# A change to a kernel

A Trainium2 kernel in Tile for eight cores. Each change is traced through the code before it is run; then its result is given, and at the end why.

## The inputs

From the reference program:

~~~python
kernel_name = 'mk_prb_d1_jaxref_r8_2a11e2'
_drawn_inputs = setup_float32
def setup_float32(seed: int=0):
    np.random.seed(seed)
    _w = jnp.asarray
    def _L0_attn_setup():
        import jax, jax.numpy as jnp
        import numpy as np
        NUM_HEADS = 16
        def _rope_tables(seq_len, head_dim, dtype):
            pos = jnp.arange(seq_len, dtype=jnp.float32)
            inv = jnp.power(10000.0, -2.0 * jnp.arange(head_dim // 2, dtype=jnp.float32) / head_dim)
            ang = pos[:, None] * inv[None, :]
            cos = jnp.repeat(jnp.cos(ang), 2, axis=-1).astype(dtype)
            sin = jnp.repeat(jnp.sin(ang), 2, axis=-1).astype(dtype)
            return (cos[None, None], sin[None, None])
        def _rotate_half_interleaved(x):
            x2 = jnp.stack([-x[..., 1::2], x[..., ::2]], axis=-1)
            return x2.reshape(x.shape)
        key = jax.random.key(0)
        k0, k1, k2, k3 = jax.random.split(key, 4)
        B, N, C = (2, 256, 128)
        s = 1.0 / np.sqrt(C)
        return {'x': jax.random.normal(k0, (B, N, C), dtype=jnp.float32), 'Wq': jax.random.normal(k1, (C, C), dtype=jnp.float32) * s, 'Wk': jax.random.normal(k2, (C, C), dtype=jnp.float32) * s, 'Wv': jax.random.normal(k3, (C, C), dtype=jnp.float32) * s}
    _L0_attn_in = _L0_attn_setup()
    def _L0_ffn_setup():
        import jax, jax.numpy as jnp
        import numpy as np
        B, S, E, H, NE, TOP_K = (4, 256, 128, 256, 8, 2)
        key = jax.random.key(0)
        ks = jax.random.split(key, 5)
        s = 0.02
        return {'x': jax.random.normal(ks[0], (B, S, E), jnp.float32), 'w1': jax.random.normal(ks[1], (NE, E, H), jnp.float32) * s, 'b1': jnp.zeros((NE, H), jnp.float32), 'w2': jax.random.normal(ks[2], (NE, H, H), jnp.float32) * s, 'b2': jnp.zeros((NE, H), jnp.float32), 'w3': jax.random.normal(ks[3], (NE, H, E), jnp.float32) * s, 'b3': jnp.zeros((NE, E), jnp.float32), 'gate_w': jax.random.normal(ks[4], (E, NE), jnp.float32) * s, 'gate_b': jnp.zeros((NE,), jnp.float32)}
    _L0_ffn_in = _L0_ffn_setup()
    _d = {'L0_attn_x': _L0_attn_in['x'], 'L0_attn_Wq': _L0_attn_in['Wq'], 'L0_attn_Wk': _L0_attn_in['Wk'], 'L0_attn_Wv': _L0_attn_in['Wv'], 'L0_ffn_w1': _L0_ffn_in['w1'], 'L0_ffn_b1': _L0_ffn_in['b1'], 'L0_ffn_w2': _L0_ffn_in['w2'], 'L0_ffn_b2': _L0_ffn_in['b2'], 'L0_ffn_w3': _L0_ffn_in['w3'], 'L0_ffn_b3': _L0_ffn_in['b3'], 'L0_ffn_gate_w': _L0_ffn_in['gate_w'], 'L0_ffn_gate_b': _L0_ffn_in['gate_b']}
    _x0 = _d['L0_attn_x']
    _d['L0_attn_x'] = jax.random.normal(jax.random.fold_in(jax.random.key(0), 1), (4, 1024, 128), dtype=_x0.dtype)
    del _x0
    return _d
def setup_float32(seed=0):
    import zlib
    import numpy as np
    out = dict(_drawn_inputs(seed))
    spreads = {'L0_ffn_b1': (0.0, 0.8),
     'L0_ffn_b2': (0.0, 0.8),
     'L0_ffn_b3': (0.0, 0.333),
     'L0_ffn_gate_b': (0.0, 0.47)}
    factors = {'L0_ffn_w1': 8.0, 'L0_ffn_w2': 8.0, 'L0_ffn_w3': 8.0, 'L0_ffn_gate_w': 2.893}
    for name, (base, spread) in spreads.items():
        noise = np.random.default_rng([zlib.crc32(name.encode()), seed]).standard_normal(out[name].shape)
        drawn = base * np.exp(spread * noise) if base else spread * noise
        out[name] = jnp.asarray(drawn.astype(out[name].dtype))
    for name, factor in factors.items():
        out[name] = (out[name] * factor).astype(out[name].dtype)
    return out
def setup_inputs():
    return {k: jnp.asarray(v).astype(jnp.bfloat16) for k, v in setup_float32(0).items()}
~~~

## The kernel

This version passes the check below.

~~~python
import contextlib
import numpy as np
import ml_dtypes
from concourse import mybir
import concourse.bass as bass
ACTF = mybir.ActivationFunctionType
ALU = mybir.AluOpType
AX = mybir.AxisListType
F32 = mybir.dt.float32
BF = mybir.dt.bfloat16
XA = (("core_a", "core_b"), None, None)
NH, D, C, NE, HID = 16, 8, 128, 8, 256
BS, NB = 64, 24
LIMIT = 64.0
NS = BS * NB
HS = NS // 2
I32 = mybir.dt.int32
I16 = mybir.dt.int16
def input_shard_spec():
    return {"L0_attn_x": XA}
def _consts():
    bf = ml_dtypes.bfloat16
    inv = np.power(10000.0, -2.0 * np.arange(4, dtype=np.float32) / 8).astype(np.float32)
    freq = inv[(np.arange(128) % 8) // 2]
    tab = np.zeros((128, 2, 2, 512), np.float32)
    col = np.arange(512)
    tok = (col % 128) * 4 + col // 128
    for h in range(2):
        ang = ((h * 512 + tok).astype(np.float32)[None, :] * freq[:, None]).astype(np.float32)
        tab[:, 0, h] = np.cos(ang)
        tab[:, 1, h] = np.sin(ang)
    ident = np.eye(128, dtype=np.float32)
    mask = np.zeros((128, 4), np.float32)
    mask[np.arange(128), (np.arange(128) % 32) // 8] = 1.0
    cb = np.zeros((128, 544), np.float32)
    cb[np.arange(128), 528 + np.arange(128) // 8] = 1.0
    cb[:, 0:128] = ident
    cb[:, 128:256] = np.arange(128)[:, None] < np.arange(128)[None, :]
    e = np.arange(8)
    cb[0:8, 256:264] = BS * (e[:, None] < e[None, :])
    cb[0:8, 264:272] = e[:, None] <= e[None, :]
    for g in range(4):
        cb[0:8, 272 + 32 * g:280 + 32 * g] = BS * (e[:, None] < e[None, :])
        cb[0:8, 400 + 32 * g:408 + 32 * g] = BS * (e[:, None] <= e[None, :])
    return tab.astype(bf), cb.astype(bf), mask
def kernel(tc, ins, outs):
    with contextlib.ExitStack() as ctx:
        _body(ctx, tc, ins, outs)
def _body(ctx, tc, ins, outs):
    nc = tc.nc
    tab_np, idb_np, mask_np = _consts()
    tab_d = nc.inline_tensor(tab_np, name="rope_tab")
    idb_d = nc.inline_tensor(idb_np, name="ident_bf")
    mask_d = nc.inline_tensor(mask_np, name="mask_f32")
    x = ins["L0_attn_x"]
    out = outs[0]
    wp = ctx.enter_context(tc.sbuf_pool(name="w", bufs=1))
    sp = ctx.enter_context(tc.sbuf_pool(name="s", bufs=2))
    fin = wp.tile([128, 4, C], BF, name="fin")
    ov = out[:, :, :].rearrange("b (h p i) c -> p (b h) i c", h=2, i=4)
    def exchange(i0, i1):
        n = i1 - i0
        every = wp.tile([128, 8, n * C], BF, name=f"every{i0}")
        with tc.collective(replica_groups=[list(range(8))], shared_outs=[every[:]], sems=1) as cc:
            (recv,) = cc.sems
            cc.remote_dma_broadcast_einops(every[:], fin[:, i0:i1, :].rearrange("p i c -> p (i c)"), remote_sem=recv, repeat="R p f -> S p R f")
            cc.wait_inc(recv, 16, acquire=[every[:]])
        nc.sync.dma_start(out=ov[:, :, i0:i1, :].rearrange("p r i c -> p r (i c)"), in_=every[:])
    ET = mybir.EngineType
    with contextlib.ExitStack() as c2:
        c2.enter_context(tc.manual_schedule(engines={ET.PE, ET.Activation, ET.DVE, ET.Pool}))
        _compute(c2, tc, ins, x, wp, sp, fin, tab_d, idb_d, mask_d, exchange)
def _compute(ctx, tc, ins, x, wp, sp, fin, tab_d, idb_d, mask_d, exchange):
    nc = tc.nc
    V, A, T, G = nc.vector, nc.scalar, nc.tensor, nc.gpsimd
    pp = ctx.enter_context(tc.psum_pool(name="ps", bufs=1))
    turn = [0]
    def ptile(shape, dt, bank, name):
        return pp.tile(shape, dt, offset=2048 * bank, bufs=1, name=name)
    def mtile(shape, dt, name):
        return ptile(shape, dt, 7, name)
    def next_bank():
        turn[0] ^= 3
        return turn[0] ^ 3
    def stile(name):
        return ptile([128, 3, 512], F32, next_bank(), name)
    xin = wp.tile([128, 2, 4, C], BF, name="xin")
    wqkv = wp.tile([128, 3, C], BF, name="wqkv")
    cb = wp.tile([128, 544], BF, name="cb")
    idb, tri, tri8 = cb[:, 0:128], cb[:, 128:256], cb[0:8, 256:272]
    tab = wp.tile([128, 2, 2, 512], BF, name="tab")
    mask = wp.tile([128, 4], F32, name="mask")
    wall = wp.tile([128, NE, 1024], BF, name="wall")
    gw = wp.tile([128, NE], BF, name="gw")
    b12 = wp.tile([128, 2, HID], BF, name="b12")
    gb = wp.tile([128, NE], BF, name="gb")
    b3 = wp.tile([NE, C], BF, name="b3")
    nc.sync.dma_start(out=xin[:], in_=x[0, :, :].rearrange("(h p i) c -> p h i c", h=2, i=4))
    half_a = A.partition_id() % 2
    nc.sync.dma_start(out=cb[:], in_=idb_d[:, :])
    for k, n in enumerate(("L0_attn_Wq", "L0_attn_Wk", "L0_attn_Wv")):
        nc.sync.dma_start(out=wqkv[:, k, :], in_=ins[n][:, :])
    nc.sync.dma_start(out=tab[:], in_=tab_d[:, :, :, :])
    G.dma_start(out=mask[:], in_=mask_d[:, :])
    half_v = V.partition_id() % 2
    G.dma_start(out=gw[:], in_=ins["L0_ffn_gate_w"][:, :])
    G.dma_start(out=gb[:], in_=ins["L0_ffn_gate_b"][None, :].to_broadcast([128, NE]))
    G.dma_start(out=b3[:], in_=ins["L0_ffn_b3"][:, :])
    nc.sync.dma_start(out=wall[:, :, 0:256], in_=ins["L0_ffn_w1"][:, :, :].rearrange("e c h -> c e h"))
    for k in range(2):
        nc.sync.dma_start(out=wall[:, :, 256 + k * 256:512 + k * 256], in_=ins["L0_ffn_w2"][:, k * 128:(k + 1) * 128, :].rearrange("e h m -> h e m"))
    for k in range(2):
        nc.sync.dma_start(out=wall[:, :, 768 + k * 128:896 + k * 128], in_=ins["L0_ffn_w3"][:, k * 128:(k + 1) * 128, :].rearrange("e h c -> h e c"))
    ones = wp.tile([128, 128], BF, name="ones")
    eps = wp.tile([128, 1], F32, name="eps")
    zr = wp.tile([128, 512], BF, name="zr")
    V.memset(zr[:], 0.0)
    def keep_warm(out, widths, start):
        for n in widths:
            T.matmul(out[:, 0:n], lhsT=zr[:, 0:128], rhs=zr[:, 0:n], start=start, stop=start, skip_group_check=True)
    dm = ptile([128, 512], F32, 5, "dm")
    keep_warm(dm, [512] * 5, True)
    warm = wp.tile([128, 1], F32, name="warm")
    V.memset(eps[:], 1e-5)
    V.memset(warm[:], 1.0)
    V.memset(ones[:], 1.0)
    A.activation(warm[:], warm[:], ACTF.Sqrt)
    vaug = wp.tile([128, 8, NH, 32], BF, name="vaug")
    io8 = wp.tile([128, NE], F32, name="io8")
    G.memset(vaug[:].bitcast(mybir.dt.uint32), 0)
    V.memset(b12[:], 0.0)
    for g in range(4):
        for l, n in enumerate(("L0_ffn_b1", "L0_ffn_b2")):
            nc.sync.dma_start(out=b12[32 * g:32 * g + NE, l, :], in_=ins[n][:, :])
    xnT = wp.tile([128, 1024], BF, name="xnT")
    xo = wp.tile([128, 4, C], BF, name="xo")
    st = [wp.tile([128, 4, 6], F32, name=f"st{h}") for h in range(2)]
    mv = [wp.tile([128, 4, 2], F32, name=f"mv{h}") for h in range(2)]
    sd = wp.tile([128, 4], F32, name="sd")
    rs = [wp.tile([128, 4], F32, name=f"rs{h}") for h in range(2)]
    nm = [wp.tile([128, 4], F32, name=f"nm{h}") for h in range(2)]
    xn = [wp.tile([128, 4, C], BF, name=f"xn{h}") for h in range(2)]
    def half(h, v):
        return xin[:, bass.ds(v if h == 0 else 1 - v, 1), :, :].rearrange("p o i c -> p (o i) c")
    def ln_stats(h, i):
        V.bn_stats(out=st[h][:, i, :], in_=half(h, half_v)[:, i, :])
    def ln_aggr(h):
        for i in range(4):
            V.bn_aggr(out=mv[h][:, i, :], in_=st[h][:, i, :])
    def ln_shift(h):
        V.scalar_tensor_tensor(out=nm[h][:], in0=mv[h][:, :, 0], scalar=-1.0, in1=rs[h][:], op0=ALU.mult, op1=ALU.mult)
    def ln_apply(h, i, eng):
        if eng is A:
            A.activation(xn[h][:, i, :], xo[:, i, :], ACTF.Identity, scale=rs[h][:, i:i + 1], bias=nm[h][:, i:i + 1])
        else:
            src = xo[:, i, :] if h == 0 else half(1, half_v)[:, i, :]
            eng.tensor_scalar(out=xn[h][:, i, :], in0=src, scalar1=rs[h][:, i:i + 1], scalar2=nm[h][:, i:i + 1], op0=ALU.mult, op1=ALU.add)
    wps = mtile([128, 3, C], BF, "wps")
    for k in range(3):
        T.transpose(wps[:, k, :], wqkv[:, k, :], idb)
    keep_warm(dm, [512] * 2, True)
    wt = wp.tile([128, 3, C], BF, name="wt")
    wr = wp.tile([128, 2, C // 2, 2], BF, name="wr")
    for i in range(4):
        ln_stats(0, i)
    A.activation(xo[:], half(0, half_a), ACTF.Copy)
    ln_aggr(0)
    A.activation(sd[:], mv[0][:, :, 1], ACTF.Sqrt, bias=eps[:])
    A.activation(wt[:], wps[:], ACTF.Copy)
    wtp = wt[:, 0:2, :].rearrange("p k (j t) -> p k j t", t=2)
    G.tensor_scalar(out=wr[:, :, :, 0], in0=wtp[:, :, :, 1], scalar1=-1.0, scalar2=None, op0=ALU.mult)
    G.tensor_copy(wr[:, :, :, 1], wtp[:, :, :, 0])
    wrf = wr[:].rearrange("p k j t -> p k (j t)")
    G.memset(vaug[:, :, :, D:D + 1], 1.0)
    mhalf = wp.tile([128, 4], F32, name="mhalf")
    G.memset(mhalf[:], -0.5)
    eul = wp.tile([128, 4, NE + 2], F32, name="eul")
    G.memset(eul[:], float(np.e))
    G.iota(io8[:], pattern=[[1, NE]], base=0, channel_multiplier=0, allow_small_or_imprecise_dtypes=True)
    ioS = wp.tile([128, NS], I16, name="ioS")
    G.iota(ioS[:], pattern=[[1, NS]], base=0, channel_multiplier=0, allow_small_or_imprecise_dtypes=True)
    ioB = wp.tile([1, NB], F32, name="ioB")
    G.iota(ioB[:], pattern=[[1, NB]], base=0, channel_multiplier=0, allow_small_or_imprecise_dtypes=True)
    ln_stats(1, 0)
    ln_stats(1, 1)
    V.reciprocal(rs[0][:], sd[:])
    ln_shift(0)
    tps = [ptile([128, 256], BF, 6, "tpa"), mtile([128, 256], BF, "tpb")]
    for i in (0, 2, 1, 3):
        ln_apply(0, i, V if i % 2 == 0 else A)
    ln_stats(1, 2)
    for i in range(4):
        T.transpose(tps[i // 2][:, (i % 2) * 128:(i % 2 + 1) * 128], xn[0][:, i, :], idb)
    V.tensor_copy(xnT[:, 0:256], tps[0][:])
    A.activation(xnT[:, 256:512], tps[1][:], ACTF.Copy)
    ln_stats(1, 3)
    ln_aggr(1)
    A.activation(warm[:], warm[:], ACTF.Exp)
    ve = wp.tile([128, 4], F32, name="ve")
    G.tensor_scalar(out=ve[:], in0=mv[1][:, :, 1], scalar1=1e-5, scalar2=None, op0=ALU.add)
    G.tensor_tensor(out=rs[1][:], in0=ve[:], in1=mhalf[:], op=ALU.pow)
    qT = wp.tile([128, 512], BF, name="qT")
    kT = wp.tile([128, 1024], BF, name="kT")
    qm = wp.tile([128, 4, 512], BF, name="qm")
    def tabs(h, c0, n):
        return tab[:, :, bass.ds(half_v if h == 0 else 1 - half_v, 1), c0:c0 + n].rearrange("p a o t -> p (a o) t")
    def qmask(h, eng, c0=0, c1=512):
        eng.tensor_scalar(out=qm[:, h, c0:c1], in0=qT[:, c0:c1], scalar1=mask[:, h:h + 1], scalar2=None, op0=ALU.mult)
    def proj(k, c0, c1, bank):
        u = ptile([128, 2, c1 - c0], F32, bank, "u%d" % bank)
        for a, w in ((0, wt), (1, wrf)):
            T.matmul(u[:, a, :], lhsT=w[:, k, :], rhs=xnT[:, c0:c1], start=(a == 0), stop=(a == 1), skip_group_check=True)
        return u
    def vproj(q, vp):
        for t in range(4):
            kt = 4 * q + t
            T.matmul(vp[:, t, :], lhsT=xnT[:, kt * 128:(kt + 1) * 128], rhs=wt[:, 2, :], start=(t == 0), stop=(t == 3), skip_group_check=True)
    def rope(u, dst, c0, c1):
        n = c1 - c0
        r = sp.tile([128, 2, 256], BF, name="rt")
        V.tensor_tensor(out=r[:, :, 0:n], in0=u[:], in1=tabs(0, c0, n), op=ALU.mult)
        return lambda: V.tensor_tensor(out=dst[:, c0:c1], in0=r[:, 0, 0:n], in1=r[:, 1, 0:n], op=ALU.add)
    uq0 = proj(0, 0, 256, 0)
    uk0 = proj(1, 0, 128, 1)
    uq1 = proj(0, 256, 512, 3)
    vp = mtile([128, 4, C], F32, "vp")
    vproj(0, vp)
    A.activation(vaug[:, 0:4, :, 0:D], vp[:].rearrange("p t (h d) -> p t h d", d=D), ACTF.Copy)
    tpx = ptile([128, 512], BF, 6, "tpx")
    for i in range(4):
        T.transpose(tpx[:, i * 128:(i + 1) * 128], xo[:, i, :], idb)
    xT = wp.tile([128, 512], BF, name="xT")
    qadd = rope(uq0, qT, 0, 256)
    kadd = rope(uk0, kT, 0, 128)
    qadd()
    kadd()
    qmask(0, V, 0, 256)
    qadd = rope(uq1, qT, 256, 512)
    qadd()
    qmask(0, V, 256, 512)
    dm2 = ptile([128, 512], F32, 5, "dm1")
    for j in range(1, 4):
        qmask(j, G)
    lgr = wp.tile([128, 5, NE], F32, name="lgr")
    QA = 384
    slots = {}
    def at(n):
        def deco(f):
            slots.setdefault(n, []).append(f)
            return f
        return deco
    rk = wp.tile([128, 2, 512], BF, name="rk")
    @at(-2)
    def _():
        gps = ptile([128, 5, NE], F32, 6, "gps")
        for i in range(4):
            T.matmul(gps[:, i, :], lhsT=xT[:, i * 128:(i + 1) * 128], rhs=gw[:], start=(i == 0), stop=False, skip_group_check=True)
        T.matmul(gps[:, 4, :], lhsT=ones[:], rhs=gw[:], start=False, stop=True, skip_group_check=True)
        V.tensor_copy(lgr[:], gps[:])
    @at(-1)
    def _():
        tp = mtile([128, 512], BF, "tp1")
        for i in range(4):
            T.transpose(tp[:, i * 128:(i + 1) * 128], xn[1][:, i, :], idb)
        V.tensor_copy(xnT[:, 512:1024], tp[:])
    @at(1)
    def _():
        kps = []
        for a in range(2):
            kps.append(ptile([128, 512], F32, 7 - a, "kp"))
            T.matmul(kps[a][:], lhsT=(wt, wrf)[a][:, 1, :], rhs=xnT[:, 512:1024], start=True, stop=True)
        for a in range(2):
            V.tensor_tensor(out=rk[:, a, :], in0=kps[a][:], in1=tabs(1, 0, 512)[:, a, :], op=ALU.mult)
        V.tensor_tensor(out=kT[:, 512:1024], in0=rk[:, 0, :], in1=rk[:, 1, :], op=ALU.add)
    @at(3)
    def _():
        vp = mtile([128, 4, C], F32, "vp1")
        vproj(1, vp)
        V.tensor_copy(vaug[:, 4:8, :, 0:D], vp[:].rearrange("p t (h d) -> p t h d", d=D))
    def bc(ap, n):
        return ap.rearrange("p (i o) -> p i o", o=1).to_broadcast([128, 4, n])
    def be(ap):
        return ap.rearrange("p (o e) -> p o e", o=1).to_broadcast([128, 4, NE])
    lg = wp.tile([128, 4, NE], F32, name="lg")
    gt = wp.tile([128, 4, NE], F32, name="gt")
    oh = wp.tile([128, 2, 4, NE], F32, name="oh")
    m8 = wp.tile([128, 4, 8], F32, name="m8")
    i8 = wp.tile([128, 4, 8], mybir.dt.uint32, name="i8")
    i8f = wp.tile([128, 4, 2], F32, name="i8f")
    gx = wp.tile([128, 4, NE + 2], F32, name="gx")
    mb = wp.tile([128, 4, NE], BF, name="mb")
    mpre = wp.tile([128, 5, NE], BF, name="mpre")
    @at(1)
    def _():
        V.tensor_tensor(out=gt[:], in0=be(lgr[:, 4, :]), in1=bc(mv[0][:, :, 0], NE), op=ALU.mult)
        V.tensor_tensor(out=gt[:], in0=lgr[:, 0:4, :], in1=gt[:], op=ALU.subtract)
        V.tensor_tensor(out=gt[:], in0=gt[:], in1=bc(rs[0][:], NE), op=ALU.mult)
        V.tensor_tensor(out=lg[:], in0=gt[:], in1=be(gb[:]), op=ALU.add)
    @at(1)
    def _():
        for i in range(4):
            V.max(out=m8[:, i, :], in_=lg[:, i, :])
        for i in range(4):
            V.max_index(out=i8[:, i, :], in_max=m8[:, i, :], in_values=lg[:, i, :])
        V.tensor_copy(i8f[:], i8[:, :, 0:2])
    @at(2)
    def _():
        for k in range(2):
            V.tensor_tensor(out=oh[:, k], in0=be(io8[:]), in1=i8f[:, :, k:k + 1].to_broadcast([128, 4, NE]), op=ALU.is_equal)
        V.tensor_tensor(out=mb[:], in0=oh[:, 0], in1=oh[:, 1], op=ALU.add)
        V.memset(mpre[:, 0, :], 0.0)
        for i in range(4):
            V.tensor_tensor(out=mpre[:, i + 1, :], in0=mpre[:, i, :], in1=mb[:, i, :], op=ALU.add)
    @at(12)
    def _():
        V.tensor_tensor(out=gx[:, :, 0:NE], in0=lg[:], in1=m8[:, :, 0:1].to_broadcast([128, 4, NE]), op=ALU.subtract)
        V.tensor_tensor(out=gx[:, :, NE:NE + 2], in0=m8[:, :, 0:2], in1=m8[:, :, 0:1].to_broadcast([128, 4, 2]), op=ALU.subtract)
        G.tensor_tensor(out=gx[:], in0=eul[:], in1=gx[:], op=ALU.pow)
    rk8 = wp.tile([128, 4, NE], F32, name="rk8")
    nbf = wp.tile([NE, 1], BF, name="nbf")
    nbb = wp.tile([NE, 128], BF, name="nbb")
    @at(5)
    def _():
        rp = mtile([128, 40], F32, "rp")
        T.matmul(rp[:, 0:32], lhsT=tri, rhs=mb[:].rearrange("p i e -> p (i e)"), start=True, stop=False, skip_group_check=True)
        T.matmul(rp[:, 0:32], lhsT=ones[:], rhs=mpre[:, 0:4, :].rearrange("p i e -> p (i e)"), start=False, stop=False, skip_group_check=True)
        T.matmul(rp[0:NE, 32:33], lhsT=mpre[:, 4, :], rhs=ones[:, 0:1], start=False, stop=True, skip_group_check=True)
        ni = wp.tile([NE, 1], I32, name="ni")
        V.tensor_scalar(out=ni[:], in0=rp[0:NE, 32:33], scalar1=float(BS - 1), scalar2=None, op0=ALU.add)
        V.tensor_scalar(out=ni[:], in0=ni[:], scalar1=6, scalar2=None, op0=ALU.logical_shift_right)
        V.tensor_copy(nbf[:], ni[:])
        V.tensor_copy(nbb[:], nbf[:].to_broadcast([NE, 128]))
        V.tensor_copy(rk8[:], rp[:, 0:32].rearrange("p (i e) -> p i e", e=NE))
    posf = wp.tile([128, 2, 4], F32, name="posf")
    posi = wp.tile([128, 2, 4], I32, name="posi")
    eoh = wp.tile([128, NS], BF, name="eoh")
    ebi = wp.tile([1, NB], I32, name="ebi")
    bcol = wp.tile([128, 2], F32, name="bcol")
    br = wp.tile([128, 16], F32, name="br")
    bhi = wp.tile([128, 1], F32, name="bhi")
    pool_oh = {(c, i): wp.tile([128, 512], BF, name=f"poh{c}{i}") for c, i in ((1, 3), (2, 0), (2, 1), (2, 2), (2, 3))}
    @at(6)
    def _():
        bp = mtile([128, 18], F32, "bp")
        T.matmul(bp[:, 0:16], lhsT=nbb[:], rhs=tri8, start=True, stop=False, skip_group_check=True)
        T.matmul(bp[:, 16:17], lhsT=cb[0:8, 272:400], rhs=nbf[:], start=False, stop=False, skip_group_check=True)
        T.matmul(bp[:, 17:18], lhsT=cb[0:8, 400:528], rhs=nbf[:], start=False, stop=True, skip_group_check=True)
        V.tensor_copy(br[:], bp[:, 0:16])
        V.tensor_copy(bcol[:], bp[:, 16:18])
        V.tensor_scalar(out=bhi[:], in0=bp[:, 17:18], scalar1=-1.0, scalar2=None, op0=ALU.add)
        eb = wp.tile([1, NB, NE], F32, name="eb")
        V.tensor_tensor(out=eb[:], in0=br[0:1, 8:16].rearrange("p (o e) -> p o e", o=1).to_broadcast([1, NB, NE]), in1=ioB[:].rearrange("p (b o) -> p b o", o=1).to_broadcast([1, NB, NE]), op=ALU.is_le)
        ebs = wp.tile([1, NB], F32, name="ebs")
        V.reduce_sum(out=ebs[:], in_=eb[:], axis=AX.X)
        V.tensor_scalar(out=ebi[:], in0=ebs[:], scalar1=float(NE - 1), scalar2=None, op0=ALU.min)
    wblk = wp.tile([128, NB, 1024], BF, name="wblk")
    nrm = wp.tile([NH, 4], F32, name="nrm")
    sqs = wp.tile([128, 3, 512], BF, name="sqs")
    flag = wp.tile([128, 1], I32, name="flag")
    attF = wp.tile([128, 4, C], F32, name="attF")
    G.memset(attF[:], 0.0)
    for c in range(3):
        src = qT[:] if c == 0 else kT[:, (c - 1) * 512:c * 512]
        @at(3 + c)
        def _(c=c, src=src):
            G.tensor_tensor(out=sqs[:, c, :], in0=src, in1=src, op=ALU.mult)
    nmx = wp.tile([128, 2, NH], BF, name="nmx")
    @at(34)
    def _():
        np_ = mtile([128, 12, NH], F32, "np")
        for c in range(12):
            T.matmul(np_[:, c, :], lhsT=sqs[:, c // 4, (c % 4) * 128:(c % 4 + 1) * 128], rhs=cb[:, 528:544], start=(c == 0), stop=(c == 11), skip_group_check=True)
        for a, c0, c1 in ((0, 0, 4), (1, 4, 12)):
            V.reduce_max(out=nmx[:, a, :], in_=np_[:, c0:c1, :].rearrange("p c h -> p h c"), axis=AX.X)
    @at(35)
    def _():
        nt = mtile([NH, 2, 128], BF, "nt")
        for a in range(2):
            T.transpose(nt[:, a, :], nmx[:, a, :], idb)
        V.reduce_max(out=nrm[:, 0:2], in_=nt[:], axis=AX.X)
        V.tensor_tensor(out=nrm[:, 3:4], in0=nrm[:, 0:1], in1=nrm[:, 1:2], op=ALU.mult)
        nb = wp.tile([NH, 1], BF, name="nb")
        V.tensor_scalar(out=nb[:], in0=nrm[:, 3:4], scalar1=LIMIT ** 2 * D, scalar2=None, op0=ALU.is_gt)
        V.tensor_copy(ovr[:], nb[:].to_broadcast([NH, 128]))
    ovr = wp.tile([NH, 128], BF, name="ovr")
    @at(37)
    def _():
        fp = mtile([128, 1], F32, "fp")
        T.matmul(fp[:], lhsT=ovr[:], rhs=ones[0:NH, 0:1], start=True, stop=True)
        V.tensor_scalar(out=flag[:], in0=fp[:], scalar1=0.5, scalar2=None, op0=ALU.is_gt)
        V.tensor_scalar(out=nf[:], in0=fp[:], scalar1=0.5, scalar2=None, op0=ALU.is_le)
        V.tensor_scalar(out=qm[:, 2:4, QA:], in0=qm[:, 2:4, QA:], scalar1=nf[:], scalar2=None, op0=ALU.mult)
    nf = wp.tile([128, 1], F32, name="nf")
    def guarded():
        ET = mybir.EngineType
        _, (fv,) = nc.values_load_multi_w_load_instructions(flag[0:1, 0:1], engines=[ET.PE, ET.Activation, ET.DVE, ET.Pool, ET.SP], min_val=0, max_val=1, skip_runtime_bounds_check_because="the result of a comparison")
        with tc.If(fv != 0, preferred_fallthrough_block=False):
            with tc.For_i(0, NH) as h:
                qh = sp.tile([128, 512], BF, name="f_q", bufs=1)
                V.tensor_tensor(out=qh[:], in0=qT[:], in1=cb[:, bass.ds(h + 528, 1)].to_broadcast([128, 512]), op=ALU.mult)
                with tc.For_i(0, 4) as i:
                    mx = sp.tile([128, 4], F32, name="f_mx")
                    for c in range(2):
                        S = mtile([128, 512], F32, "f_s")
                        T.matmul(S[:], lhsT=qh[:, bass.ds(i * 128, 128)], rhs=kT[:, c * 512:(c + 1) * 512], start=True, stop=True)
                        V.reduce_max(out=mx[:, c:c + 1], in_=S[:], axis=AX.X)
                    V.tensor_tensor(out=mx[:, 2:3], in0=mx[:, 0:1], in1=mx[:, 1:2], op=ALU.max)
                    V.tensor_scalar(out=mx[:, 3:4], in0=mx[:, 2:3], scalar1=-D ** -0.5, scalar2=None, op0=ALU.mult)
                    P = sp.tile([128, 2, 512], BF, name="f_p", bufs=1)
                    for c in range(2):
                        S = mtile([128, 512], F32, "f_s2")
                        T.matmul(S[:], lhsT=qh[:, bass.ds(i * 128, 128)], rhs=kT[:, c * 512:(c + 1) * 512], start=True, stop=True)
                        A.activation(P[:, c, :], S[:], ACTF.Exp, scale=D ** -0.5, bias=mx[:, 3:4])
                    PT = sp.tile([128, 8, 128], BF, name="f_pt", bufs=1)
                    for c in range(2):
                        tp = mtile([128, 4, 128], BF, "f_t")
                        for t in range(4):
                            T.transpose(tp[:, t, :], P[:, c, t * 128:(t + 1) * 128], idb)
                        V.tensor_copy(PT[:, 4 * c:4 * c + 4, :], tp[:])
                    O = mtile([128, 32], F32, "f_o")
                    for kt in range(8):
                        T.matmul(O[:], lhsT=PT[:, kt, :], rhs=vaug[:, kt, bass.ds(h, 1), :].rearrange("p o d -> p (o d)"), start=(kt == 0), stop=(kt == 7))
                    rc = sp.tile([128, 1], F32, name="f_rc")
                    V.reciprocal(rc[:], O[:, D:D + 1])
                    V.tensor_scalar(out=attF[:, bass.ds(i, 1), bass.ds(h * D, D)].rearrange("p o d -> p (o d)"), in0=O[:, 0:D], scalar1=rc[:], scalar2=None, op0=ALU.mult)
            for j, ni in ((0, 4), (1, 4), (2, 3)):
                V.tensor_tensor(out=rows(fin, 0, ni, j), in0=rows(attF, 0, ni, j), in1=rows(acc, 0, ni, j), op=ALU.add)
            hv = [t[:, 3, :].rearrange("p (g j d) -> p j g d", g=4, j=4)[:, 2:4] for t in (acc, attF)]
            V.tensor_tensor(out=hv[0], in0=hv[0], in1=hv[1], op=ALU.add)
    @at(6)
    def _():
        V.tensor_tensor(out=rk8[:], in0=rk8[:], in1=be(br[:, 0:NE]), op=ALU.add)
        pk = wp.tile([128, 2, 4, NE], F32, name="pk")
        for k in range(2):
            V.tensor_tensor(out=pk[:, k], in0=oh[:, k], in1=rk8[:], op=ALU.mult)
        V.reduce_sum(out=posf[:], in_=pk[:], axis=AX.X)
        V.tensor_copy(posi[:], posf[:])
        for b0 in range(0, NB, 8):
            _, ev = nc.values_load_multi_w_load_instructions(ebi[0:1, b0:b0 + 8], engines=[mybir.EngineType.SP], min_val=0, max_val=NE - 1, skip_runtime_bounds_check_because="the expert index is a clamped count of at most NE - 1")
            for w0, w1, c0, c1 in ((0, 1024, 0, 8),) if b0 < 16 else ((0, 1024, 0, 4), (0, 256, 4, 8), (256, 1024, 4, 8)):
                for b in range(c0, c1):
                    nc.sync.dma_start(out=wblk[:, b0 + b, w0:w1], in_=wall[:, bass.ds(ev[b], 1), w0:w1].rearrange("p o f -> p (o f)"))
        G.tensor_scalar(out=clamp[:], in0=ioS[:], scalar1=bcol[:, 0:1], scalar2=bhi[:], op0=ALU.max, op1=ALU.min)
        for c, i in pool_oh:
            G.tensor_scalar(out=pool_oh[c, i][:], in0=ioS[:, c * 512:(c + 1) * 512], scalar1=posf[:, 1, i:i + 1], scalar2=None, op0=ALU.is_equal)
    clamp = wp.tile([128, NS], I16, name="clamp")
    for c in range(3):
        @at(14 + 2 * c)
        def _(c=c):
            w = slice(c * 512, (c + 1) * 512)
            V.tensor_tensor(out=eoh[:, w], in0=clamp[:, w], in1=ioS[:, w], op=ALU.is_equal)
    xs = wp.tile([128, NS], BF, name="xs")
    for c in range(3):
        ohc = wp.tile([128, 4, 512], BF, name=f"ohc{c}")
        box = []
        for i in range(4):
            @at(9 + 4 * c + i - (c == 2 and i > 1))
            def _(c=c, i=i, ohc=ohc, box=box):
                if i == 0:
                    box.append(mtile([128, 512], F32, "xp"))
                T.matmul(box[0][:], lhsT=xn[0][:, i, :], rhs=ohc[:, i, :], start=(i == 0), stop=(i == 3))
                if i == 3:
                    V.tensor_copy(xs[:, c * 512:(c + 1) * 512], box[0][:])
        for i in range(4):
            @at(7 + 4 * c + i - (c == 2 and i > 1))
            def _(c=c, i=i, ohc=ohc):
                it = ioS[:, c * 512:(c + 1) * 512]
                o2 = pool_oh.get((c, i)) or sp.tile([128, 512], BF, name="o2")
                V.tensor_scalar(out=ohc[:, i, :], in0=it, scalar1=posf[:, 0, i:i + 1], scalar2=None, op0=ALU.is_equal)
                if (c, i) not in pool_oh:
                    V.tensor_scalar(out=o2[:], in0=it, scalar1=posf[:, 1, i:i + 1], scalar2=None, op0=ALU.is_equal)
                V.tensor_tensor(out=ohc[:, i, :], in0=ohc[:, i, :], in1=o2[:], op=ALU.add)
    hid = {}
    hps = {}
    def moe_tile(l, h, part, bank):
        hps[l, h, part] = (ptile([128, 1024 >> part], F32, bank, "hp%d" % part), bank)
    def moe_bias(*lst):
        for l, h, part, m, g in lst:
            t, w, s0 = hps[l, h, part][0], 512 >> part, 512 * part
            r = slice(32 * g, 32 * g + 32)
            T.matmul(t[:, m * w:(m + 1) * w], lhsT=b12[r, l, m * 128:(m + 1) * 128], rhs=eoh[r, h * HS + s0:h * HS + s0 + w], start=(part == 0 or m == 0), stop=False, skip_group_check=True)
    def moe_blocks(l, h, part):
        t, w = hps[l, h, part][0], 512 >> part
        K = l + 1
        todo_ = [(k, m, bb) for k in range(K) for m in range(2) for bb in range(w // BS)]
        for k, m, bb in todo_:
            bl = 8 * part + bb
            b = h * (NB // 2) + bl
            dst = t[:, m * w + bb * BS:m * w + (bb + 1) * BS]
            end = k == K - 1 and bb == w // BS - 1 and (part == 0 or m == 1)
            if l == 0:
                T.matmul(dst, lhsT=wblk[:, b, m * 128:(m + 1) * 128], rhs=xs[:, b * BS:(b + 1) * BS], start=False, stop=end, skip_group_check=True)
            else:
                T.matmul(dst, lhsT=wblk[:, b, 256 + k * 256 + m * 128:384 + k * 256 + m * 128], rhs=hid_of(0, h, k, bl), start=False, stop=end, skip_group_check=True)
    def moe_mm(l, h):
        if l == 0:
            b0 = next_bank()
            for part in range(2):
                moe_tile(0, h, part, b0 + 2 * part)
            lst = [(0, h, 0, 0, 0), (0, h, 0, 1, 1), (0, h, 1, 0, 2), (0, h, 1, 1, 2)]
            if h == 1:
                moe_tile(1, 0, 0, 6)
                lst[3:3] = [(1, 0, 0, 0, 3)]
                lst.append((1, 0, 0, 1, 0))
            moe_bias(*lst)
            moe_blocks(0, h, 0)
            moe_blocks(0, h, 1)
        elif h == 0:
            moe_blocks(1, 0, 0)
            moe_tile(1, 0, 1, hps[0, 0, 1][1])
            moe_tile(1, 1, 0, hps[0, 0, 0][1])
            moe_bias((1, 0, 1, 0, 0), (1, 1, 0, 0, 1), (1, 1, 0, 1, 2), (1, 0, 1, 1, 0))
            moe_blocks(1, 0, 1)
        else:
            moe_tile(1, 1, 1, hps[0, 1, 1][1])
            moe_blocks(1, 1, 0)
            moe_bias((1, 1, 1, 0, 3), (1, 1, 1, 1, 3))
            moe_blocks(1, 1, 1)
        return [hps[l, h, part][0] for part in range(2)]
    def hid_of(l, h, k, bl):
        t = hid[l, h][bl // 8]
        return t[:, k, (bl % 8) * BS:(bl % 8 + 1) * BS]
    def moe_act(l, h, S):
        t = [wp.tile([128, 2, 512 >> u], BF, name=f"hid{l}{h}{u}") for u in range(2)]
        for m0, m1 in ((0, 1), (1, 2)) if (l, h) == (0, 0) else ((0, 2),):
            A.activation(t[0][:, m0:m1], S[0][:].rearrange("p (m t) -> p m t", m=2)[:, m0:m1], ACTF.Gelu)
        A.activation(t[1][:], S[1][:].rearrange("p (m t) -> p m t", m=2), ACTF.Gelu)
        hid[l, h] = t
    acc = wp.tile([128, 4, C], F32, name="acc")
    att = wp.tile([128, 4, C], F32, name="att")
    ysb = wp.tile([128, NS // 128, C], BF, name="ysb")
    yd = nc.dram_tensor("y_rows", [NS, C], BF)
    ysel = wp.tile([128, 2, 4, C], BF, name="ysel")
    gw2 = wp.tile([128, 4, 2], F32, name="gw2")
    done = []
    def gate_weights():
        gs = wp.tile([128, 4], F32, name="gs")
        V.reduce_sum(out=gs[:], in_=gx[:, :, 0:NE], axis=AX.X)
        V.reciprocal(gs[:], gs[:])
        V.tensor_tensor(out=gw2[:], in0=gx[:, :, NE:NE + 2], in1=bc(gs[:], 2), op=ALU.mult)
    MOE_AT = 23
    def l3(r):
            yp = mtile([128, 4, C], F32, "yp")
            for t in range(4):
                T.matmul(yp[:, t, :], lhsT=eoh[0:NE, (4 * r + t) * 128:(4 * r + t + 1) * 128], rhs=b3[:], start=(t == 0), stop=False, skip_group_check=True)
            for t in range(4):
                for u in range(2):
                    b = 2 * (4 * r + t) + u
                    h, bl = divmod(b, NB // 2)
                    for k in range(2):
                        T.matmul(yp[u * 64:u * 64 + 64, t, :], lhsT=hid_of(1, h, k, bl), rhs=wblk[:, b, 768 + k * 128:896 + k * 128], start=False, stop=(t == 3 and k == 1), skip_group_check=True)
            V.tensor_copy(ysb[:, 4 * r:4 * r + 4, :], yp[:])
            if r == 0:
                keep_warm(ptile([128, 512], F32, 6, "dm2"), [512] * 3, True)
            if r == 2:
                nc.sync.dma_start(out=yd[:, :].rearrange("(t p) c -> p t c", p=128), in_=ysb[:])
                for i in range(4):
                    for k in range(2):
                        G.indirect_dma_start(out=ysel[:, k, i, :], out_offset=None, in_=yd[:, :], in_offset=bass.IndirectOffsetOnAxis(ap=posi[:, k, i:i + 1], axis=0))
    slots.setdefault(MOE_AT + 2, []).append(lambda: l3(0))
    slots.setdefault(MOE_AT + 3, []).append(lambda: l3(1))
    def add_up(j, ni):
        a, b = rows(att, 0, ni, j), rows(acc, 0, ni, j)
        if j == 3:
            V.copy_predicated(out=a, mask=flag[:].rearrange("p (o u) -> p o u", o=1).to_broadcast([128, 4 * ni, D]), data=rows(attF, 0, ni, j))
        V.tensor_tensor(out=rows(fin, 0, ni, j), in0=a, in1=b, op=ALU.add)
    @at(MOE_AT + 19)
    def combine():
        for i in range(4):
            V.scalar_tensor_tensor(out=acc[:, i, :], in0=ysel[:, 0, i, :], scalar=gw2[:, i, 0:1], in1=xo[:, i, :], op0=ALU.mult, op1=ALU.add)
            V.scalar_tensor_tensor(out=acc[:, i, :], in0=ysel[:, 1, i, :], scalar=gw2[:, i, 1:2], in1=acc[:, i, :], op0=ALU.mult, op1=ALU.add)
        for j, ni in list(done):
            add_up(j, ni)
        done.append("all")
    full = [((j, kt, g), 0, 512) for j in range(2) for kt in range(8) for g in range(4)]
    part = [((j, kt, g), 0, QA) for j in (2, 3) for kt in range(8) for g in range(4)]
    groups = []
    for lst in (full, part):
        cuts = list(range(0, 61, 3)) + [62, 64]
        for i0, i1 in zip(cuts, cuts[1:]):
            groups.append([(*b, m, 0) for m, b in enumerate(lst[i0:i1])])
    chunks = [(j, hk, g) for j in (2, 3) for hk in range(2) for g in range(4)]
    for i in range(0, 16, 3):
        grp = [((j, 4 * hk + t, g), QA, 128, m, 128 * t) for m, (j, hk, g) in enumerate(chunks[i:i + 3]) for t in range(4)]
        groups.append(sorted(grp, key=lambda b: (b[0][0], b[4], b[3])))
    pv, todo, late, live = {}, [], [], [None, False]
    def new_pv(j, q0):
        if q0:
            return pv.get((2, q0)) or ptile([128, 2, 4, 16], F32, 6, "pvb")
        return ptile([128, 512], F32, 6, "pv") if j < 2 else ptile([128, 3, 4, 16], F32, 6, "pva")
    def do_pv(final=False, units=99):
        first = True
        seen = []
        while todo:
            if todo[0][1] not in seen:
                seen.append(todo[0][1])
            if len(seen) > units:
                return
            ((j, kt, g), q0, nq, m, c), pt = todo[0]
            if (j, q0) not in pv:
                if not first and not final:
                    return
                pv[j, q0] = new_pv(j, q0)
            first = False
            todo.pop(0)
            o = pv[j, q0]
            if q0:
                T.matmul(o[:, j - 2, g, :], lhsT=pt[:, m, c:c + nq], rhs=vaug[:, kt, 4 * g + j, 0:16], start=(j == 2 and kt + g == 0), stop=(j == 3 and kt == 7 and g == 3), skip_group_check=True)
                continue
            end = kt == 7 and g == 3
            if j >= 2:
                live[:] = [o[:].rearrange("p i g d -> p (i g d)"), kt > 0 and not end]
                for i in range(3):
                    T.matmul(o[:, i, g, :], lhsT=pt[:, m, i * 128:(i + 1) * 128], rhs=vaug[:, kt, 4 * g + j, 0:16], start=(kt + g + i == 0), stop=(end and i == 2), skip_group_check=True)
                if end:
                    finish_a(j)
                continue
            live[:] = [o, kt > 0 and not end]
            T.matmul(o[32 * g:32 * g + 32, 0:nq], lhsT=vaug[:, kt, 4 * g + j, :], rhs=pt[:, m, c:c + nq], start=(kt == 0), stop=(kt == 7))
            if end:
                ot = wp.tile([128, 512], BF, name=f"ot{j}")
                V.tensor_copy(ot[:], o[:])
                late.append((j, ot))
    def rows(t, i0, i1, j):
        return t[:].rearrange("p i (g j d) -> p (i g) j d", g=4, j=4)[:, 4 * i0:4 * i1, j, :]
    def scale(o, rc, dst):
        V.reciprocal(rc, o[:, :, D])
        V.tensor_tensor(out=dst, in0=o[:, :, 0:D], in1=rc.rearrange("p (n o) -> p n o", o=1).to_broadcast([128, rc.shape[1], D]), op=ALU.mult)
    def finish(j, ot):
        op = mtile([128, 16, 32], BF, "op")
        for i in range(4):
            T.transpose(op[:, 4 * i:4 * i + 4, :].rearrange("p g d -> p (g d)"), ot[:, i * 128:(i + 1) * 128], idb)
        rc = sp.tile([128, 16], F32, name="rc")
        scale(op, rc[:], rows(att, 0, 4, j))
        done.append((j, 4))
    def finish_a(j):
        rc = sp.tile([128, 16], F32, name="rc")
        scale(pv[j, 0][:].rearrange("p i g d -> p (i g) d"), rc[:, 0:12], rows(att, 0, 3, j))
        done.append((j, 3))
        if "all" in done:
            add_up(j, 3)
        if j == 3:
            exchange(0, 3)
    def finish_b():
        o = pv[3, QA]
        rc = wp.tile([128, 2, 4], F32, name="rcb")
        V.reciprocal(rc[:], o[:, :, :, D])
        ab = wp.tile([128, 2, 4, D], F32, name="attb")
        V.scalar_tensor_tensor(out=ab[:], in0=o[:, :, :, 0:D], scalar=nf[:], in1=rc[:].rearrange("p j (g o) -> p j g o", o=1).to_broadcast([128, 2, 4, D]), op0=ALU.mult, op1=ALU.mult)
        hv = [t[:, 3, :].rearrange("p (g j d) -> p j g d", g=4, j=4)[:, 2:4] for t in (fin, acc)]
        V.tensor_tensor(out=hv[0], in0=ab[:], in1=hv[1], op=ALU.add)
        exchange(3, 4)
    units = groups[:MOE_AT] + [(0, 0), (0, 1), (1, 0), (1, 1)] + groups[MOE_AT:]
    sps = {}
    def do_s(n):
        if n >= len(units):
            return
        if not isinstance(units[n], list):
            sps[n] = moe_mm(*units[n])
            return
        sps[n] = stile("sps")
        for (j, kt, g), q0, nq, m, c in units[n]:
            T.matmul(sps[n][:, m, c:c + nq], lhsT=kT[32 * g:32 * g + 32, kt * 128:(kt + 1) * 128], rhs=qm[32 * g:32 * g + 32, j, q0:q0 + nq], start=True, stop=True)
    def do_s0(c0):
        S = stile("sps")
        for (j, kt, g), _, _, m, _ in units[0]:
            T.matmul(S[:, m, c0:c0 + 256], lhsT=kT[32 * g:32 * g + 32, kt * 128:(kt + 1) * 128], rhs=qm[32 * g:32 * g + 32, j, c0:c0 + 256], start=True, stop=True)
        return S
    sp0 = do_s0(0)
    uk1 = proj(1, 128, 256, 7)
    keep_warm(dm2, [512] * 3, True)
    sps[0] = do_s0(256)
    rope(uk1, kT, 128, 256)()
    uk2 = proj(1, 256, 512, 7)
    V.tensor_copy(xT[:], tpx[:])
    kadd = rope(uk2, kT, 256, 512)
    ln_shift(1)
    kadd()
    ln_apply(1, 0, V)
    pt0 = sp.tile([128, 3, 512], BF, name="pt", bufs=6)
    A.activation(pt0[:, :, 0:256], sp0[:, :, 0:256], ACTF.Exp, scale=D ** -0.5)
    do_s(1)
    for f in slots.pop(-2):
        f()
    for i in range(1, 4):
        ln_apply(1, i, V)
    for n, grp in enumerate(units):
        fl = list(late)[:1] if n in (MOE_AT + 8, MOE_AT + 10) or n > MOE_AT + 13 else []
        if not isinstance(grp, list):
            moe_act(*grp, sps[n])
        else:
            pt = pt0 if n == 0 else sp.tile([128, 3, 512], BF, name="pt", bufs=6)
            L = max(b[3] for b in grp) + 1
            w0, w = 256 * (n == 0), max(b[4] + b[2] for b in grp)
            A.activation(pt[:, 0:L, w0:w], sps[n][:, 0:L, w0:w], ACTF.Exp, scale=D ** -0.5)
            todo.extend((b, pt) for b in grp)
        if n == MOE_AT - 2:
            do_pv()
        do_s(n + 2)
        if n == len(units) - 7:
            guarded()
        if n == 0:
            keep_warm(ptile([128, 512], F32, 6, "dm3"), [512] * 2, True)
            for f in slots.pop(-1):
                f()
        if n == 2:
            keep_warm(mtile([128, 512], F32, "dm4"), [512] * 4, True)
        if n == MOE_AT + 9:
            gate_weights()
        if n == MOE_AT + 6:
            l3(2)
        elif n > 2 and not MOE_AT - 1 <= n < MOE_AT + 4:
            do_pv(units=1 if n == 3 else 2)
        if live[1] and (6 < n < 17 or MOE_AT + 4 <= n < MOE_AT + 13):
            keep_warm(live[0], [512, 128] if n < 9 else [192] * (2 if n < MOE_AT + 6 else 0 if n == MOE_AT + 6 else 1) if n > MOE_AT else [192], False)
        for a in fl:
            late.remove(a)
            finish(*a)
        for f in slots.pop(n, []):
            f()
    do_pv(True)
    assert not slots, sorted(slots)
    assert not late
    finish_b()
~~~

## The check

Each version is built for the chip and then run in the instruction-level simulator with its race detector on. The run must end, and the outputs must be finite and agree with the reference within bounds. A version can fail by a data race, a semaphore race, a deadlock, NaN or inf, wrong values, a read of memory that it has not written, or a refusal by the build. The simulator fills memory that was never written with NaN and refuses most reads of bytes that still belong to an earlier tile. Tile gives a tile its slot at its first write; tiles of one tag take their slots in the order in which the code first writes them, while other ready work may be reordered; a deadlock over slots is found when the kernel is built.

## Change 1, to the kernel above

~~~diff
--- before.py
+++ after.py
@@ -659,13 +659,14 @@
             sps[n] = moe_mm(*units[n])
             return
         sps[n] = stile("sps")
-        for (j, kt, g), q0, nq, m, c in units[n]:
+        for (j, kt, g), q0, nq, m, c in units[n][n == 1:]:
             T.matmul(sps[n][:, m, c:c + nq], lhsT=kT[32 * g:32 * g + 32, kt * 128:(kt + 1) * 128], rhs=qm[32 * g:32 * g + 32, j, q0:q0 + nq], start=True, stop=True)
     def do_s0(c0):
         S = stile("sps")
-        for (j, kt, g), _, _, m, _ in units[0]:
-            T.matmul(S[:, m, c0:c0 + 256], lhsT=kT[32 * g:32 * g + 32, kt * 128:(kt + 1) * 128], rhs=qm[32 * g:32 * g + 32, j, c0:c0 + 256], start=True, stop=True)
-        return S
+        for i in range(4):
+            j, kt, g = full[i][0]
+            T.matmul(S[:, i // 2, (i % 2) * 256:(i % 2) * 256 + 256], lhsT=kT[32 * g:32 * g + 32, kt * 128:(kt + 1) * 128], rhs=qm[32 * g:32 * g + 32, j, c0:c0 + 256], start=True, stop=True, skip_group_check=True)
+        return S[:, 0:2, :].rearrange("p b (u c) -> p (b u) c", u=2)
     sp0 = do_s0(0)
     uk1 = proj(1, 128, 256, 7)
     keep_warm(dm2, [512] * 3, True)
@@ -677,8 +678,8 @@
     ln_shift(1)
     kadd()
     ln_apply(1, 0, V)
-    pt0 = sp.tile([128, 3, 512], BF, name="pt", bufs=6)
-    A.activation(pt0[:, :, 0:256], sp0[:, :, 0:256], ACTF.Exp, scale=D ** -0.5)
+    pt0 = wp.tile([128, 6, 512], BF, name="pt0")
+    A.activation(pt0[:, 0:4, 0:256], sp0, ACTF.Exp, scale=D ** -0.5)
     do_s(1)
     for f in slots.pop(-2):
         f()
@@ -688,11 +689,17 @@
         fl = list(late)[:1] if n in (MOE_AT + 8, MOE_AT + 10) or n > MOE_AT + 13 else []
         if not isinstance(grp, list):
             moe_act(*grp, sps[n])
+        elif n < 2:
+            if n == 0:
+                A.activation(pt0[:, 0:4, 256:512], sps[0], ACTF.Exp, scale=D ** -0.5)
+            else:
+                A.activation(pt0[:, 4:6, :], sps[1][:, 1:3, :], ACTF.Exp, scale=D ** -0.5)
+            todo.extend(((b[0], b[1], b[2], b[3] + 3 * n, b[4]), pt0) for b in grp)
         else:
-            pt = pt0 if n == 0 else sp.tile([128, 3, 512], BF, name="pt", bufs=6)
+            pt = sp.tile([128, 3, 512], BF, name="pt", bufs=6)
             L = max(b[3] for b in grp) + 1
-            w0, w = 256 * (n == 0), max(b[4] + b[2] for b in grp)
-            A.activation(pt[:, 0:L, w0:w], sps[n][:, 0:L, w0:w], ACTF.Exp, scale=D ** -0.5)
+            w = max(b[4] + b[2] for b in grp)
+            A.activation(pt[:, 0:L, 0:w], sps[n][:, 0:L, 0:w], ACTF.Exp, scale=D ** -0.5)
             todo.extend((b, pt) for b in grp)
         if n == MOE_AT - 2:
             do_pv()
~~~

### Trace

1. The hunks, in order.
 - `do_s` iterates `units[n][n == 1:]`, so unit 1 loses its first block. The tile is still `stile("sps")`, three PSUM banks.
 - `do_s0` issues four matmuls, for `full[0..3]`, each 256 columns wide, at bank `i // 2`, column `(i % 2) * 256`. It returns an AP of shape [128, 4, 256].
 - `pt0` becomes a `wp` tile [128, 6, 512] BF, and its first Exp covers `pt0[:, 0:4, 0:256]`.
 - The unit loop gains a branch for n < 2, with block index `b[3] + 3 * n`. Later units take `pt` as before, without the n == 0 offset.

2. Does the slice drop the right block? `full` runs j, then kt, then g, and the first cuts are 0, 3, 6. Unit 0 is (0,0,0), (0,0,1), (0,0,2). Unit 1 is (0,0,3) at m=0, (0,1,0) at m=1 and (0,1,1) at m=2. `do_s0` now also computes `full[3]` = (0,0,3), and `do_s(1)` computes m=1 and m=2 only. For n = 2 and for n = 30 the slice is `[0:]`, the whole list. The tuple units return before this line. No block is lost or doubled.

3. Do indices in `pt0` match? First Exp: AP index i of `sp0` is (i // 2, i % 2), that is block i, columns 0:256. Second Exp: `sps[0]` holds the same four blocks for query columns 256:512, stored to `pt0[:, 0:4, 256:512]`. At n=1, `sps[1][:, 1:3, :]` goes to `pt0[:, 4:6, :]`. The todo entries for n=1 carry m = 3, 4, 5: index 3 is (0,0,3), and 4 and 5 are the two kt=1 blocks. `do_pv` reads `pt[:, m, c:c + nq]` with nq=512, every column written by then. Bank 0 of `sps[1]` is never written and never read, since the Exp starts at 1.

4. Are the operands of the fourth block ready? It needs `kT[96:128, 0:128]` and `qm[96:128, 0, c0:c0 + 256]`. `kadd()` on `uk0` writes `kT[:, 0:128]` over all partitions, and `qmask(0, V, 0, 256)` then `qmask(0, V, 256, 512)` write `qm`. The kt=1 blocks in `do_s(1)` need `kT[:, 128:256]`, written by `rope(uk1, kT, 128, 256)()` earlier in the code. Values are sound on that side.

5. Does the merged list upset `do_pv`? With `units=1` at n=3, `seen` holds one `pt0` for both groups, so six blocks are taken instead of three; all belong to (0, 0) and PSUM tile "pv". At n=3, unit 1's Exp is already issued. The count only limits grouping, so nothing is consumed early. The `pt` tag loses two users of its six slots, which cannot tighten the rotation.

6. Space: the new tile is 6 * 512 * 2 = 6144 bytes and `pt` still reserves 6 * 3072 = 18432. Large entries of `wp`, in bytes: `wblk` 49152, `wall` 16384, `ohc` 12288, `hid` 12288, `every` 8192, `vaug` 8192, `pool_oh` 5120, `tab` 4096, `qm` 4096. These sum to 119808. The 3072-byte ones (`ioS`, `eoh`, `sqs`, `clamp`, `xs`, `ysb`) add 18432, giving 138240. The 2048-byte ones (`xin`, `xnT`, both `xn` together, `kT`, `rk`, `attF`, `acc`, `att`, `ysel`, both `ot` together) add 20480, giving 158720. The 1024-byte ones (`fin`, `b12`, `zr`, `xo`, `qT`, `xT`) add 6144, giving 164864. `cb`, `wqkv`, `wt`, `wr` and `eb` add 3904, giving 168768. The remaining small tiles come to roughly 5000, so about 173800. With `pt0` that is about 179900. Pool `sp` has `rt` 2048, `f_q` 1024, `f_p` 2048, `f_pt` 2048, `o2` 2048, `pt` 18432 and about 256 small: 27904. The total is near 207800, against about 212,800 usable. Roughly 5 KB stays free, and the rounding left in the small tiles is well below that.

7. PSUM placement of `do_s0`. `stile` is [128, 3, 512] F32 at bank 0 or 3. With 256 fp32 columns per block, i=0 takes columns 0:256 of the first bank, i=1 takes columns 256:512 of the same bank, and i=2 and i=3 share the second bank. Each write stays inside one bank. Each is start and stop with no accumulation, so clearing the written bits of the neighbour costs nothing. The ScalarE read of [128, 4, 256] is a regular fp32 pattern.

8. Can the two matmuls in one bank run at once? Their operands are `lhsT=kT[32 * g:32 * g + 32, ...]` and `rhs=qm[32 * g:32 * g + 32, ...]`, with g = 0 for i=0 and g = 1 for i=1. They occupy row tiles 0 and 32 of the array. Page "TensorE: Matmul & The Clock Gate" of the Trainium skill states that matmuls in distinct row groups run concurrently, starting about 4 ns apart, while 256 columns stream for over 100 ns. So i=0 and i=1 overlap while both write all 128 partitions of one bank.

9. Is that overlap allowed? The "PSUM — Partial Sum Buffer" page of the Trainium skill says different row tiles may not access one bank at the same time, that software must keep them apart, and that measured cases raise a collision at four or more fp32 columns. Disjoint columns do not help, because the rule goes by bank and quadrant. Here 256 columns collide in all four quadrants.

10. Does anything in the code separate them? Between i=0 and i=1 the loop contains no other instruction, and both are on `T`. Tile gives two TensorE writes queue order only, which does not cover row tiles. Both belong to one PSUM tile, so no slot wait falls between them either. `skip_group_check=True` alters a group check, not timing. The removed code put g = 0, 1, 2 at m = 0, 1, 2, one bank per row tile.

11. Do other writers show the same pattern? In `chunks`, each m keeps one g across its four columns. In `moe_bias`, part 0 places g=0 and g=1 in separate banks, and part 1 uses g=2 for both halves of its single bank. Only the new loop mixes row tiles of one tiling mode in a bank of one tile. It repeats for i=2 (g=2) and i=3 (g=3), and again in `do_s0(256)`.

12. Weighing. Indices, readiness and space hold; the arithmetic would give the right numbers if the writes were serial. The conflict of step 8 occurs on every schedule, since the pairs are adjacent on one queue with nothing between, and it is met first in `sp0 = do_s0(0)`. The forecast is a failure by PSUM bank conflict between row tiles; the remaining doubt is whether the detector models row-tile concurrency.

Verdict before the run: it fails with a data race (chance of passing: 10 in 100).

### Result

The version failed with a data race.

~~~text
concourse.bass_interp.WorkerRaceCondition: Worker process crashed during simulation: 1 (exit code 1), 2 (exit code 1), 3 (exit code 1), 4 (exit code 1), 5 (exit code 1), 6 (exit code 1), 7 (exit code 1), 8 (exit code 1)
Worker 1 raised bass_rust.PsumBankConflict: PSUM bank conflict (core 0): PE WRITE(sps_316) and the earlier PE WRITE(sps_316) both use PSUM bank 0, partitions 0-31, and nothing orders them: the earlier instruction is PE instruction #58 and engine PE is only synchronized with PE instructions through #36. PSUM collision: two Tensor Engine matmuls from different row tiles (stationary operands at SBUF partitions 0 and 32, tiling mode 32x128) write the same PSUM bank quadrant (partitions 0-127 and 0-127) without ordering. The PE array runs different row tiles of one tiling mode concurrently; on trn2 [cut]
Prior Instruction I-317 :  PE Matmult wait:S[DVE_88]>=31 out=[dt.float32@sps_316_set:[[1536, 128], [1, 256]]] in=[dt.bfloat16@qm_234_set:[[2048, 32], [1, 256]], dt.bfloat16@kT_233_set:[[1024, 32], [1, 128]]] start_tensor_calc=True stop_tensor_calc=True tile_size=(32, 128) tile_position=(0, 0) ldweights=False  layer=timed_kernel
Current Instruction I-318 :  PE Matmult out=[dt.float32@sps_316_set+256:[[1536, 128], [1, 256]]] in=[dt.bfloat16@qm_234_set+65536:[[2048, 32], [1, 256]], dt.bfloat16@kT_233_set+32768:[[1024, 32], [1, 128]]] start_tensor_calc=True stop_tensor_calc=True tile_size=(32, 128) tile_position=(32, 0) ldweights=False  layer=timed_kernel
Prior Instruction Traceback:
File "kernel.py", line 48, in kernel
_body(ctx, tc, ins, outs)
File "kernel.py", line 72, in _body
_compute(c2, tc, ins, x, wp, sp, fin, tab_d, idb_d, mask_d, exchange)
File "kernel.py", line 670, in _compute
sp0 = do_s0(0)
~~~

## Trying a fix

Steps 7 to 10 found this fault, with step 11 on its recurrence. The message ties it to sps_316: I-317 (i=0, tile_position=(0, 0)) and I-318 (i=1, tile_position=(32, 0), offset +256) write PSUM bank 0. PE is synchronized only through #36, so #58 is unordered. Block 3 needs its own bank.

~~~diff
--- before.py
+++ after.py
@@ -664,8 +664,8 @@
     def do_s0(c0):
         S = stile("sps")
-        for i in range(4):
+        for i in range(3):
             j, kt, g = full[i][0]
-            T.matmul(S[:, i // 2, (i % 2) * 256:(i % 2) * 256 + 256], lhsT=kT[32 * g:32 * g + 32, kt * 128:(kt + 1) * 128], rhs=qm[32 * g:32 * g + 32, j, c0:c0 + 256], start=True, stop=True, skip_group_check=True)
-        return S[:, 0:2, :].rearrange("p b (u c) -> p (b u) c", u=2)
+            T.matmul(S[:, i, c0:c0 + 256], lhsT=kT[32 * g:32 * g + 32, kt * 128:(kt + 1) * 128], rhs=qm[32 * g:32 * g + 32, j, c0:c0 + 256], start=True, stop=True)
+        return S[:, :, c0:c0 + 256]
     sp0 = do_s0(0)
     uk1 = proj(1, 128, 256, 7)
@@ -675,4 +675,6 @@
     uk2 = proj(1, 256, 512, 7)
     V.tensor_copy(xT[:], tpx[:])
+    sx = ptile([128, 512], F32, 6, "sx")
+    T.matmul(sx[:], lhsT=kT[96:128, 0:128], rhs=qm[96:128, 0, :], start=True, stop=True)
     kadd = rope(uk2, kT, 256, 512)
     ln_shift(1)
@@ -680,5 +682,6 @@
     ln_apply(1, 0, V)
     pt0 = wp.tile([128, 6, 512], BF, name="pt0")
-    A.activation(pt0[:, 0:4, 0:256], sp0, ACTF.Exp, scale=D ** -0.5)
+    A.activation(pt0[:, 0:3, 0:256], sp0, ACTF.Exp, scale=D ** -0.5)
+    A.activation(pt0[:, 3, :], sx[:], ACTF.Exp, scale=D ** -0.5)
     do_s(1)
     for f in slots.pop(-2):
@@ -692,5 +695,5 @@
         elif n < 2:
             if n == 0:
-                A.activation(pt0[:, 0:4, 256:512], sps[0], ACTF.Exp, scale=D ** -0.5)
+                A.activation(pt0[:, 0:3, 256:512], sps[0], ACTF.Exp, scale=D ** -0.5)
             else:
                 A.activation(pt0[:, 4:6, :], sps[1][:, 1:3, :], ACTF.Exp, scale=D ** -0.5)
~~~

Blocks 0 to 2 take one bank each, and block 3 takes bank 6 between the read of tpx and the first write of gps, so no bank holds two unordered row tiles. All six blocks of pt0 are written before do_pv reads them, and SBUF use is unchanged. The new risk is the wait of sx on the xT copy and of gps on the Exp of sx; both follow code order, so no cycle appears. A second hidden fault in the shortened unit 1 remains possible. Chance of passing: 87 in 100.

The patched version passed the check.

The pass confirms that bank 6 was free for `sx` and that every element of `pt0` was written before its read; the patched version was not run on a chip. The patch cures the fault, since each row tile now has its own bank. It gives up the Exp over four blocks in both query halves: a separate Exp handles `sx`, whose matmul waits for the `xT` copy, while `gps` waits for that Exp. The second pair and `do_s0(256)` are mended too.

## Why change 1 failed

The rule that decides the case is in the PSUM page of the Trainium skill: different row tiles may not write one bank and quadrant at the same time, and software must order such writes. Queue order is not enough, since row tiles run concurrently. Before the change, `m` chose the bank in `do_s0`, and each `m` had its own `g`.

The fault is not the simulator's alone: that page measured error 1004 at four or more fp32 columns per matmul; here there are 256.

The trace in hindsight. The forecast was right. Steps 8 to 10 decided it, and the failure came at `sp0 = do_s0(0)`, as step 12 foretold. Step 11 is too general: the `g` values it gives for `moe_bias` are those of layer 0 alone. In layer 1, part 0 uses 3 and 0 or 1 and 2, and part 1 uses 0 or 3 for both halves. Each bank of a tile still gets one `g` from these calls, so its conclusion stands. The large SBUF terms of step 6 recount to 168768 bytes, but its roughly 5000 bytes of small tiles were an estimate. The patched version keeps the same [128, 6, 512] `pt0`, so its build confirms that the space suffices. The result settles the one doubt left in step 12: the detector does model row-tile concurrency within one PSUM tile.

To carry over. When a change packs several matmul outputs into one PSUM bank and quadrant, check the start partition of each stationary operand: slices at 0 and 32 are different row tiles, and within one tiling mode neither disjoint columns nor queue order keeps their writes apart. Give each row tile of one tiling mode its own bank, or order the writes by a wait or an explicit drain.
